# A change to a kernel

A Trainium2 kernel in Tile. Each change is traced through the code before it is run; then its result is given, and at the end why.

## The inputs

From the reference program:

~~~python
kernel_name = 'mk_prb_d2_jaxref_r4_e6f30c'
~~~

The reference program's inputs, by name, type and shape:

~~~text
L0_attn_x: float32 [8, 512, 256]
L0_attn_Wq: float32 [256, 1024]
L0_attn_bq: float32 [1024]
L0_attn_Wk: float32 [256, 1024]
L0_attn_bk: float32 [1024]
L0_attn_Wv: float32 [256, 1024]
L0_attn_bv: float32 [1024]
L0_attn_Wo: float32 [1024, 256]
L0_attn_bo: float32 [256]
L0_ffn_weight_int8: int8 [256, 256]
L0_ffn_weight_scale: float32 [256, 1]
L0_ffn_bias: float32 [256]
L1_attn_compare_left: float32 [256, 64]
L1_attn_compare_right: float32 [256, 64]
L1_attn_threshold: float32 [1]
L1_attn_gate_bias: float32 [1]
L1_ffn_W_r: float32 [256, 256]
L1_ffn_W_k: float32 [256, 256]
L1_ffn_W_v: float32 [256, 256]
L1_ffn_mu_r: float32 [256]
L1_ffn_mu_k: float32 [256]
~~~

## The kernel

This version passes the check below.

~~~python
from contextlib import ExitStack
import concourse.bass as bass
import concourse.tile as tile
from concourse import mybir
from concourse.masks import make_causal_mask, make_identity
from concourse._compat import with_exitstack
F32 = mybir.dt.float32
BF16 = mybir.dt.bfloat16
I8 = mybir.dt.int8
AF = mybir.ActivationFunctionType
ALU = mybir.AluOpType
AX = mybir.AxisListType
PSUM = bass.MemoryType.PSUM
P = 128
B, S, D = 8, 512, 256
H, L = 16, 64
NT = S // P
NK = D // P
NG = H // 4
NP = H // 2
KC = 64
WARM = 13
LN_EPS = 1e-5
Q_EPS = 1e-5
MASKED = -8e9
BIG = 3.0e38
Q = 32
NH = NP // 4
UNITS = ((15,), (14, 0), (13, 1), (12, 2), (11, 3), (10, 4), (9, 5), (8, 6), (7,))
RUNS = (UNITS[0:2], UNITS[2:4], UNITS[4:6], UNITS[6:8], UNITS[8:9])
PLACE = {i: n for n, i in enumerate(i for us in UNITS for i in us)}
BIAS = 2 * S
TURNS = BIAS + 3 * NP
ROUND = 12582912.0
@with_exitstack
def two_layers(
    ctx: ExitStack, tc, x, turns, Wq, Wk, Wv, Wo, w8, rows, sides, second, gates, out,
):
    nc = tc.nc
    const = ctx.enter_context(tc.tile_pool(name="const", bufs=1))
    big = ctx.enter_context(tc.tile_pool(name="big", bufs=2))
    small = ctx.enter_context(tc.tile_pool(name="small", bufs=8))
    xpool = ctx.enter_context(tc.tile_pool(name="xpool", bufs=1))
    far = ctx.enter_context(tc.tile_pool(name="far", bufs=1, space=bass.MemoryType.DRAM))
    ps = ctx.enter_context(tc.tile_pool(name="ps", bufs=8, space=PSUM))
    def bank(name):
        return ps.tile([P, S], F32, tag="b", name=name)
    def whole(name, columns=S):
        t = big.tile([P, NK * (S + 1)], F32, tag="big", name=name)
        return t[:, : NK * columns].rearrange("p (k n) -> p k n", k=NK)
    def tokens(b):
        return x[b].rearrange("(t p) c -> p t c", p=P)
    def output_tile(name):
        return xpool.tile([P, NT, D], F32, tag="x1", name=name, bufs=3)
    x1_far = [far.tile([P, NT * D], F32, name=f"x1f_{b}") for b in range(B - 1)]
    xn_far = [far.tile([P, 4, NK * S // 4], F32, name=f"xnf_{b}") for b in range(B)]
    def load_x(b, parts=1):
        t = xpool.tile([P, NT, D], F32, tag="x", name=f"x_{b}")
        for h in range(parts):
            rows = slice(h * NT // parts, (h + 1) * NT // parts)
            nc.sync.dma_start(t[:, rows, :], tokens(b)[:, rows, :])
        return t
    cs = const.tile([P, TURNS], F32, name="cs")
    wqkv = [const.tile([P, NG, NK, 4 * L], F32, name=f"w{n}") for n in "qkv"]
    def load_group(which, g, n=1):
        nc.sync.dma_start(wqkv[which][:, g : g + n], (Wq, Wk, Wv)[which][:, g : g + n])
    x_next = [load_x(0, 2)]
    load_group(0, 0)
    load_group(1, 0)
    nc.sync.dma_start(cs, turns)
    load_group(0, 1)
    load_group(1, 1)
    load_group(2, 0, 2)
    load_group(1, 2, 2)
    ident = const.tile([P, P], F32, name="ident")
    make_identity(nc, ident)
    warm = bank("warm")
    for _ in range(WARM):
        nc.tensor.matmul(warm[:, :P], ident, ident, start=True, stop=True)
    cmask = const.tile([P, S], F32, name="cmask")
    nc.gpsimd.memset(cmask, 0.0)
    for j in range(4):
        own = cmask[j * Q : j * Q + Q, S - Q :]
        nc.gpsimd.affine_select(
            out=own, in_=own, compare_op=ALU.is_ge, fill=MASKED, base=0,
            pattern=[[-1, Q]], channel_multiplier=1,
        )
    mhalf = const.tile([P, NT], F32, name="mhalf")
    nc.gpsimd.memset(mhalf, -0.5)
    crl = const.tile([P, NK, 2 * KC], F32, name="crl")
    w2 = wqkv[1].rearrange("p g k n -> p (g k n)")[:, : 3 * NK * D].rearrange(
        "p (j k n) -> p j k n", j=3, k=NK
    )
    gs = const.tile([P, 2 * NK + 2], F32, name="gs")
    nmus = const.tile([P, 2 * NK], F32, name="nmus")
    tg = gs[:, 2 * NK :]
    w8b = const.tile([P, NK, D], BF16, name="w8b")
    rw = const.tile([P, 3, D], F32, name="rw")
    bob = rw[:, 1, :]
    xs = const.tile([P, 2], F32, name="xs")
    def load_second():
        nc.scalar.dma_start(crl, sides.rearrange("(k p) n -> p k n", p=P))
        nc.scalar.dma_start(gs, gates)
    def spread_second():
        nc.vector.tensor_scalar(crl[:, :, :KC], crl[:, :, :KC], 1.0 / D**0.5, None, ALU.mult)
        nc.vector.tensor_scalar(nmus, gs[:, : 2 * NK], -1.0, 1.0, ALU.mult, ALU.add)
    def statistics(src, name, parts=1, power=True):
        st = small.tile([P, NT, 6], F32, tag="st", name=f"st_{name}", bufs=2)
        mv = small.tile([P, NT, 2], F32, tag="mv", name=f"mv_{name}", bufs=2)
        ve = small.tile([P, NT], F32, tag="ve", name=f"ve_{name}", bufs=2)
        rstd = small.tile([P, NT], F32, tag="rstd", name=f"rstd_{name}", bufs=2)
        for h in range(parts):
            rows = slice(h * NT // parts, (h + 1) * NT // parts)
            for t in range(NT)[rows]:
                nc.vector.bn_stats(st[:, t, :], src[:, t, :])
            for t in range(NT)[rows]:
                nc.vector.bn_aggr(mv[:, t, :], st[:, t, :])
            if power:
                nc.vector.tensor_scalar(ve[:, rows], mv[:, rows, 1], LN_EPS, None, ALU.add)
                nc.gpsimd.tensor_tensor(rstd[:, rows], ve[:, rows], mhalf[:, rows], ALU.pow)
        if power:
            return mv, rstd
        def later():
            nc.vector.tensor_scalar(ve, mv[:, :, 1], LN_EPS, None, ALU.add)
            nc.gpsimd.tensor_tensor(rstd, ve, mhalf, ALU.pow)
            return mv, rstd
        return later
    def normalise(src, dst, stats, engine=None):
        mv, rstd = stats
        for t in range(NT):
            (engine or nc.vector).tensor_scalar(
                dst[:, t, :], src[:, t, :], mv[:, t, 0:1], rstd[:, t : t + 1],
                ALU.subtract, ALU.mult,
            )
    x1s = {}
    def fetch_output(b, dst):
        x1s[b] = dst
        nc.sync.dma_start(dst.rearrange("p t n -> p (t n)"), x1_far[b])
    def fetch_input(b, r):
        r_ = r.rearrange("p (a n) -> p a n", a=4)
        for m in range(4):
            nc.sync.dma_start(r_[bass.ts(m, Q)], xn_far[b][:, m].rearrange("(a k) n -> k a n", a=4))
        return r
    def round_input(r):
        nc.gpsimd.tensor_scalar(r, r, xs[:, 1:2], ROUND, ALU.mult, ALU.add)
    def clip(r, xq):
        nc.vector.tensor_scalar(
            xq.rearrange("p (n a r) -> p n a r", a=4, r=Q), r.rearrange("p (a n r) -> p n a r", a=4, r=Q),
            -ROUND, -128.0, ALU.add, ALU.max,
        )
        nc.vector.tensor_scalar(xq, xq, 127.0, 127.0, ALU.min, ALU.min)
    def add_quantised(b, half, xq, u):
        rows = slice(2 * half, 2 * half + 2)
        acc = bank(f"acc_{b}_{half}").rearrange("p (j n) -> p j n", j=2)
        xq_ = xq.rearrange("p (k n) -> p k n", k=NK)
        for j in range(2):
            for k in range(NK):
                nc.tensor.matmul(
                    acc[:, j, :], xq_[:, k, bass.ts(2 * half + j, P)], w8b[:, k, :],
                    start=(k == 0), stop=(k == NK - 1),
                )
        u = u.rearrange("p (j n) -> p j n", j=2)
        for j in range(2):
            nc.vector.scalar_tensor_tensor(
                u[:, j, :], acc[:, j, :], xs[:, 0:1], rw[:, 0, :], ALU.mult, ALU.mult
            )
        nc.gpsimd.tensor_tensor(x1s[b][:, rows, :], x1s[b][:, rows, :], u, ALU.add)
    xns, xts, mixed, lr, pcs, sums = {}, {}, {}, {}, {}, {}
    def norm(b, dst):
        xns[b] = dst
        stats = statistics(x1s[b], f"b{b}")
        return lambda: normalise(x1s[b], dst, stats)
    def turn_input(b, dst):
        nc.vector.memset(dst[:, :, 0:1], 0.0)
        for k in range(NK):
            pb = bank(f"pyt_{b}_{k}")
            for t in range(NT):
                nc.tensor.transpose(
                    pb[:, bass.ts(t, P)], xns[b][:, t, bass.ts(k, P)], ident
                )
            nc.scalar.copy(dst[:, k, 1:], pb)
        xts[b] = dst
    def sides_of(b, one, two):
        pb = bank(f"plr_{b}")
        for k in range(NK):
            nc.tensor.matmul(
                pb, crl[:, k, :], xts[b][:, k, 1:], start=(k == 0), stop=(k == NK - 1)
            )
        nc.scalar.copy(one, pb)
        nc.sync.dma_start(two[:KC, :], one[KC:, :])
        nc.sync.dma_start(two[KC:, :], one[:KC, :])
        lr[b] = one, two
    first_sides = wqkv[0].rearrange("p g k n -> p (g k n)")[:, : 2 * S].rearrange(
        "p (t s) -> p t s", t=2
    )
    with ExitStack() as c0:
        c0.enter_context(tc.manual_schedule())
        def pool(name, bufs, **kw):
            return c0.enter_context(tc.tile_pool(name=name, bufs=bufs, **kw))
        work = pool("work", 1)
        qk = pool("qk", 4)
        prob = pool("prob", 4)
        attp = pool("att", 4)
        away = pool("away", 2, space=bass.MemoryType.DRAM)
        def line(name):
            return work.tile([P, S], F32, tag="w", name=name, bufs=2)
        wo = work.tile([P, NP, D], F32, name="wo")
        rest = {}
        def load_rest():
            rest[0] = work.tile([P, NK, D // 4], mybir.dt.int32, tag="xq", name="w8i")
            for dst, src in (
                (wo, Wo.rearrange("(c p) n -> p c n", p=P)),
                (rest[0], w8.rearrange("(k p) n -> p k n", p=P)),
                (rw, rows.to_broadcast([P, 3 * D]).rearrange("p (r n) -> p r n", r=3)),
            ):
                nc.scalar.dma_start(dst, src)
        def spread_rest():
            nc.vector.tensor_copy(w8b, rest.pop(0).bitcast(I8))
        xnT = {}
        amax = work.tile([P, B], F32, name="amax")
        normed, seen = {}, {}
        def look_at(b, power=True):
            xt = x_next.pop(0)
            seen[b] = xt, statistics(xt, f"a{b}", parts=2 if b == 0 else 1, power=power)
        def norm_input(b, engine=None):
            xt, stats = seen.pop(b)
            normalise(xt, xt, stats() if callable(stats) else stats, engine)
            normed[b] = xt
        def greatest_of(b):
            nc.vector.tensor_reduce(
                amax[:, b : b + 1], normed[b], AX.XY, ALU.max, apply_absolute_value=True
            )
        def prepare(b):
            norm_input(b)
            greatest_of(b)
        def turned_input(b):
            t = big.tile([P, NK * (S + 1)], F32, tag="big", name=f"xnT_{b}")[:, : NK * S]
            xnT[b] = t.rearrange("p (a k n) -> p k a n", a=4, k=NK)
            return t
        def turn_x(b):
            xn = normed.pop(b)
            t = work.tile([P, 4, NK, NT, Q], F32, tag="xnl", name=f"xs_{b}")
            for k in range(NK):
                nc.vector.transpose(
                    t[:, :, k].rearrange("p m t r -> p t m r"),
                    xn[:, :, bass.ts(k, P)].rearrange("p t (m q) -> p t m q", m=4),
                )
            nc.sync.dma_start(
                xn_far[b], t.rearrange("p m k t r -> p m (k t r)")
            )
            fetch_input(b, turned_input(b))
        def keep_input(b):
            flat = kept.pop(b).rearrange("p (a n) -> p a n", a=4)
            for m in range(4):
                nc.sync.dma_start(
                    xn_far[b][:, m].rearrange("(a k) n -> k a n", a=4), flat[bass.ts(m, Q)]
                )
        kept = {}
        def transpose_x(b):
            xn = normed.pop(b)
            kept[b] = turned_input(b)
            for k in range(NK):
                pb = bank(f"pxt_{b}_{k}")
                for t in range(NT):
                    nc.tensor.transpose(
                        pb[:, bass.ts(t, P)], xn[:, t, bass.ts(k, P)], ident
                    )
                nc.scalar.copy(
                    xnT[b][:, k].rearrange("p a (t r) -> p t a r", r=Q),
                    pb.rearrange("p (t a r) -> p t a r", a=4, r=Q),
                )
            if b > 0:
                keep_input(b)
        spread = {}
        def greatest():
            m = small.tile([P, 1], F32, tag="m", name="m", bufs=1)
            nc.vector.tensor_reduce(m, amax, AX.X, ALU.max)
            spread[0] = line("mm")[:, :P]
            nc.vector.tensor_copy(spread[0], m.to_broadcast([P, P]))
        def scale_of_x():
            pb = bank("pmax")
            nc.tensor.transpose(pb[:, :P], spread.pop(0), ident)
            g = small.tile([P, 1], F32, tag="g", name="g", bufs=1)
            nc.vector.tensor_reduce(g, pb[:, :P], AX.X, ALU.max)
            nc.vector.tensor_scalar(xs[:, 0:1], g, 1.0 / 127.0, Q_EPS, ALU.mult, ALU.max)
            nc.vector.reciprocal(xs[:, 1:2], xs[:, 0:1])
        atts = {}
        def fetch(b):
            x1s[b] = output_tile(f"x1_{b}")
            nc.sync.dma_start(x1s[b], tokens(b))
        def add_biases(b):
            for t in range(NT):
                nc.gpsimd.tensor_tensor(x1s[b][:, t, :], x1s[b][:, t, :], bob, ALU.add)
        products = {}
        def output_product(at, half):
            pw = bank(f"pw_{at}_{half}").rearrange("p (j n) -> p j n", j=2)
            for j in range(2):
                tok = bass.ts(2 * half + j, P)
                for p in range(4):
                    nc.tensor.matmul(
                        pw[:, j, :], atts[at, p][:, tok], wo[:, 4 * (at % NH) + p, :],
                        start=(p == 0), stop=(p == 3),
                    )
            products[at, half] = pw
        def add_output(at, half):
            b, g = divmod(at, NH)
            rows = slice(2 * half, 2 * half + 2)
            nc.vector.tensor_tensor(
                x1s[b][:, rows, :], products.pop((at, half)), x1s[b][:, rows, :], ALU.add
            )
            if g == NH - 1 and half == 1 and b < B - 1:
                nc.sync.dma_start(x1_far[b], x1s[b].rearrange("p t n -> p (t n)"))
        def finish(at):
            for half in range(2):
                output_product(at, half)
                add_output(at, half)
        heads_of, vs = {}, {}
        evicted, stores = {}, {}
        def project_qk(at, which):
            b, g = divmod(at, NG)
            w = wqkv[which]
            l, y = (
                prob.tile([P, 2, S], F32, tag="p", name=f"{tag}_{at}_{which}") if at == 1 else
                work.tile([P, 2, S], F32, tag=tag, name=f"{tag}_{at}_{which}", bufs=2) for tag in "ly"
            )
            for t in range(2):
                pb = bank(f"pq_{at}_{which}_{t}")
                for k in range(NK):
                    nc.tensor.matmul(
                        pb.rearrange("p (t a r) -> p t a r", a=4, r=Q), w[:, g, k, bass.ts(t, P)],
                        xnT[b][:, k].rearrange("p a (t r) -> p t a r", r=Q),
                        start=(k == 0), stop=(k == NK - 1),
                    )
                bias = BIAS + which * NP + 2 * g + t
                nc.scalar.activation(l[:, t, :], pb, AF.Identity, bias=cs[:, bias : bias + 1])
            for n in range(4):
                nc.sync.dma_start(y[bass.ts(n ^ 1, Q)], l[bass.ts(n, Q)])
            evicted[at, which] = l, y
        def turn_qk(at, which):
            turn_own(at, which)
            turn_other(at, which)
        def times(dst, src, first):
            table = cs[:, first : first + S]
            nc.vector.tensor_tensor(
                dst, src, table[:, None, :].to_broadcast([P, 2, S]), ALU.mult
            )
        def turn_own(at, which):
            h = qk.tile([P, 2, S], F32, tag=f"h{which}", name=f"h_{at}_{which}")
            times(h, evicted[at, which][0], 0)
            heads_of[at, which] = h
        def turn_other(at, which, engine=None):
            _, y = evicted.pop((at, which))
            h = heads_of[at, which]
            times(y, y, S)
            (engine or nc.gpsimd).tensor_tensor(h, h, y, ALU.add)
        def project_v(at, halves=(0, 1)):
            b, g = divmod(at, NH)
            if 0 in halves:
                stores[at] = away.tile([4, P, NT * P], F32, tag="v", name=f"va_{at}")
            for half in halves:
                v = work.tile([P, 4, 2, P], F32, tag="v", name=f"v_{at}_{half}", bufs=2)
                for j in range(2):
                    pb = bank(f"pv_{at}_{half}_{j}")
                    for k in range(NK):
                        nc.tensor.matmul(
                            pb.rearrange("p (g n) -> p g n", g=2),
                            xnT[b][:, k, 2 * half + j],
                            wqkv[2][:, 2 * g : 2 * g + 2, k, :],
                            start=(k == 0), stop=(k == NK - 1),
                        )
                    nc.scalar.copy(v[:, :, j, :], pb.rearrange("p (r n) -> p r n", r=4))
                nc.sync.dma_start(
                    stores[at][:, :, half * 2 * P : half * 2 * P + 2 * P].rearrange("r p n -> p r n"),
                    v.rearrange("p r t n -> p r (t n)"),
                )
        def load_v(at):
            there = stores.pop(at)
            vs[at] = work.tile([P, 4, NT, P], F32, tag="vr", name=f"vr_{at}")
            for j in range(4):
                nc.sync.dma_start(
                    vs[at][j * Q : j * Q + Q].rearrange("p c t n -> p c (t n)"),
                    there[j].rearrange("(c k) n -> k c n", c=4),
                )
        scored, chances, turned, sums_of, weighed = {}, {}, {}, {}, {}
        def scores(at, run):
            for us in RUNS[run]:
                banks = [bank(f"sc_{at}_{us[0]}_{e}") for e in range(2)]
                col = 0
                for i in us:
                    n = Q * (i + 1)
                    scored[at, i] = [b[:, col : col + n] for b in banks]
                    for j in range(4):
                        q, k = (heads_of[2 * at + j // 2, which] for which in range(2))
                        for e in range(2):
                            rows = slice(e * L, e * L + L)
                            nc.tensor.matmul(
                                scored[at, i][e][j * Q : j * Q + Q, :],
                                q[rows, j % 2, bass.ts(i, Q)], k[rows, j % 2, :n],
                                start=True, stop=True,
                            )
                    col += n
        def soften(at, run):
            if at not in sums_of:
                sums_of[at] = [
                    small.tile([P, 2 * len(PLACE)], F32, tag=f"{n}16", name=f"{n}_{at}", bufs=2)
                    for n in ("nm", "sm", "rs")
                ]
            nm, sm, _ = sums_of[at]
            for us in RUNS[run]:
                if (at, run) == (last, 0):
                    p = qk.tile([P, 2, S], F32, tag="h0", name=f"p_{at}_{us[0]}")
                elif (at, run) == (0, len(RUNS) - 1):
                    p = work.tile([P, 2, S], F32, tag="xnl", name=f"p_{at}_{us[0]}")
                else:
                    p = prob.tile([P, 2, S], F32, tag="p", name=f"p_{at}_{us[0]}")
                col = 0
                for i in us:
                    n = Q * (i + 1)
                    chances[at, i] = p[:, :, col : col + n]
                    for e, sc in enumerate(scored.pop((at, i))):
                        c = 2 * PLACE[i] + e
                        nc.vector.tensor_tensor_reduce(
                            p[:, e, col : col + n], sc, cmask[:, S - n :], -1.0 / L**0.5, BIG,
                            ALU.add, ALU.min, nm[:, c : c + 1],
                        )
                        nc.scalar.activation(
                            p[:, e, col : col + n], p[:, e, col : col + n], AF.Exp,
                            bias=nm[:, c : c + 1], scale=-1.0, accum_out=sm[:, c : c + 1],
                        )
                    col += n
        def divide(at, run, on_act=False):
            _, sm, rs = sums_of[at]
            for us in RUNS[run]:
                first = 2 * PLACE[us[0]]
                which = slice(first, first + 2 * len(us))
                nc.vector.reciprocal(rs[:, which], sm[:, which])
                for i in us:
                    for e in range(2):
                        c = 2 * PLACE[i] + e
                        p = chances[at, i][:, e, :]
                        if on_act and us is RUNS[run][-1]:
                            nc.scalar.activation(p, p, AF.Copy, scale=rs[:, c : c + 1])
                        else:
                            nc.gpsimd.tensor_scalar(p, p, rs[:, c : c + 1], 1.0, ALU.mult, ALU.mult)
        def pitch(c):
            return NT * 4 - 4 * c - 1
        def turn(at, run):
            if at not in turned:
                turned[at] = [
                    prob.tile([P, 2, 4 * pitch(c) + 1, Q], F32, tag=f"t{c}", name=f"t_{at}_{c}", bufs=1)
                    for c in range(NT)
                ]
            for i in (i for us in RUNS[run] for i in us):
                p = chances.pop((at, i))
                for c in range(i // 4 + 1):
                    n = min(4, i + 1 - 4 * c)
                    at_ = i - 4 * c
                    nc.vector.transpose(
                        turned[at][c][:, :, at_ : at_ + (n - 1) * pitch(c) + 1 : pitch(c), :],
                        p[:, :, c * P : c * P + n * Q].rearrange("p e (c n) -> p e c n", n=Q),
                    )
        half = S // Q // 2
        by_turns = [0, *(i for n in range(1, half - 1) for i in (n, 2 * half - 1 - n)), half - 1, half, 2 * half - 1]
        def weigh(at):
            t = turned.pop(at)
            banks = [bank(f"av_{at}_{j}") for j in range(4)]
            for i in by_turns:
                c, m = divmod(i, 4)
                for j in range(4):
                    rows = slice(j * Q, j * Q + Q)
                    for e in range(2):
                        nc.tensor.matmul(
                            banks[j][e * L : e * L + L, i * Q :],
                            vs[at][rows, c, m, bass.ts(e, L)],
                            t[c][rows, e, m * pitch(c) + m : m * pitch(c) + NT * 4 - 4 * c, :],
                            start=(i == by_turns[0]), stop=(i == by_turns[-1]),
                        )
            weighed[at] = banks
        def keep_weighed(at):
            g = at % NH
            for j, av in enumerate(weighed.pop(at)):
                atts[at, j] = attp.tile([P, S], F32, tag="att", name=f"att_{at}_{j}")
                bv = BIAS + 2 * NP + 4 * g + j
                nc.scalar.activation(atts[at, j], av, AF.Identity, bias=cs[:, bv : bv + 1])
        cuts = {}
        def cut(pool_, shape, tag, n, length=NT * D):
            t = pool_.tile(shape, F32, tag=tag, name=f"cut_{tag}", bufs=1)
            axes = " ".join("abcd"[: len(shape) - 1])
            t = t.rearrange(f"p {axes} -> p ({axes})")
            cuts[tag] = [t[:, k * length : (k + 1) * length] for k in range(n)]
        def by_tokens(t):
            return t.rearrange("p (t n) -> p t n", t=NT)
        late = {}
        def fetch_late(b):
            if b < B - 1:
                tag, k = {2: ("vr", 0), 3: ("vr", 1), 4: ("t1", 0), 5: ("t1", 1), 6: ("t2", 0)}[b]
                fetch_output(b, by_tokens(cuts[tag][k]))
            if b > 2:
                late[b] = fetch_input(b, cuts["wo"][b % 2])
        def round_late(b):
            round_input(late[b])
        def clip_late(b):
            xq = work.tile([P, NK * S], BF16, tag="xq", name=f"xq_{b}")
            clip(late.pop(b), xq)
            return xq
        def complete(b, xq):
            for half in range(2):
                add_quantised(b, half, xq, line(f"u_{b}_{half}"))
        def mix_before(b, s):
            mx = work.tile([P, NK, S], F32, tag="yl"[s], name=f"mix_{b}_{s}", bufs=2)
            for k in range(NK):
                nc.scalar.activation(
                    mx[:, k, :], xts[b][:, k, :S], AF.Copy,
                    scale=nmus[:, s * NK + k : s * NK + k + 1],
                )
            mixed[b, s] = mx
        def mix_own(b, s):
            mx = mixed[b, s]
            for k in range(NK):
                if b > 1 and s == 0:
                    own = line(f"own_{b}_{k}")
                    nc.scalar.activation(
                        own, xts[b][:, k, 1:], AF.Copy, scale=gs[:, s * NK + k : s * NK + k + 1]
                    )
                    nc.gpsimd.tensor_tensor(mx[:, k, :], mx[:, k, :], own, ALU.add)
                    continue
                nc.vector.scalar_tensor_tensor(
                    mx[:, k, :], xts[b][:, k, 1:], gs[:, s * NK + k : s * NK + k + 1], mx[:, k, :],
                    ALU.mult, ALU.add,
                )
        def compare(b):
            one, two = lr.pop(b)
            es = [qk.tile([P, 2, S], F32, tag="h0", name=f"e_{b}_{n}") for n in range(2)]
            nm = small.tile([P, NT], F32, tag="nm4", name=f"nm4_{b}", bufs=2)
            nb = small.tile([P, NT], F32, tag="nb4", name=f"nb4_{b}", bufs=2)
            sm = small.tile([P, NT], F32, tag="sm4", name=f"sm4_{b}", bufs=2)
            rs = small.tile([P, NT], F32, tag="rs4", name=f"rs4_{b}", bufs=2)
            cs_ = [bank(f"c_{b}_{i}") for i in range(NT)]
            for i in range(NT):
                left, right = (one, two) if i % 2 == 0 else (two, one)
                rows = slice(i % 2 * KC, i % 2 * KC + KC)
                nc.tensor.matmul(
                    cs_[i], left[rows, bass.ts(i, P)], right[rows, :], start=True, stop=True
                )
            for i, c in enumerate(cs_):
                nc.vector.tensor_reduce(nm[:, i : i + 1], c, AX.X, ALU.max, negate=True)
                if i % 2:
                    two_ = slice(i - 1, i + 1)
                    nc.vector.tensor_scalar(
                        nb[:, two_], nm[:, two_], tg[:, 1:2], tg[:, 1:2], ALU.subtract, ALU.add
                    )
            moves = []
            for i, c in enumerate(cs_):
                e = es[i // 2][:, i % 2, :]
                nc.scalar.activation(
                    e, c, AF.Exp, bias=nb[:, i : i + 1], accum_out=sm[:, i : i + 1]
                )
                nc.vector.scalar_tensor_tensor(
                    e, c, tg[:, 0:1], e, ALU.is_gt, ALU.mult
                )
                if i % 2 and by_squares(b):
                    moves.append(turn_squares(b, i // 2, es[i // 2]))
            nc.vector.reciprocal(rs, sm)
            pcs[b], sums[b] = moves or es, rs
        def key(b):
            xk = mixed.pop((b, 1))
            kk = prob.tile([P, NK, S], F32, tag="p", name=f"kk_{b}")
            for m in range(NK):
                pb = bank(f"pk_{b}_{m}")
                for k in range(NK):
                    nc.tensor.matmul(
                        pb, w2[:, 1, k, bass.ts(m, P)], xk[:, k, :],
                        start=(k == 0), stop=(k == NK - 1),
                    )
                nc.scalar.activation(kk[:, m, :], pb, AF.Relu)
                nc.gpsimd.tensor_tensor(kk[:, m, :], kk[:, m, :], kk[:, m, :], ALU.mult)
            return kk
        def gate(b):
            xr = mixed.pop((b, 0))
            r = prob.tile([P, NT, D], F32, tag="p", name=f"gate_{b}")
            for half in range(2):
                pb = bank(f"pg_{b}_{half}").rearrange("p (j n) -> p j n", j=2)
                for j in range(2):
                    for k in range(NK):
                        nc.tensor.matmul(
                            pb[:, j, :], xr[:, k, bass.ts(2 * half + j, P)], w2[:, 0, k, :],
                            start=(k == 0), stop=(k == NK - 1),
                        )
                nc.scalar.activation(r[:, 2 * half : 2 * half + 2, :], pb, AF.Sigmoid)
            return r
        def value(b, half, r, kk):
            rows = slice(2 * half, 2 * half + 2)
            pb = bank(f"pvv_{b}_{half}").rearrange("p (j n) -> p j n", j=2)
            for j in range(2):
                for k in range(NK):
                    nc.tensor.matmul(
                        pb[:, j, :], kk[:, k, bass.ts(2 * half + j, P)], w2[:, 2, k, :],
                        start=(k == 0), stop=(k == NK - 1),
                    )
            nc.vector.tensor_tensor(r[:, rows, :], pb, r[:, rows, :], ALU.mult)
            nc.gpsimd.tensor_tensor(r[:, rows, :], r[:, rows, :], x1s[b][:, rows, :], ALU.add)
        def by_squares(b):
            return 0 < b < B - 1
        def turn_squares(b, n, e):
            there = qk.tile([P, 4, 2, Q, NT], F32, tag="h1", name=f"stc_{b}_{n}")
            for i in range(2):
                nc.vector.transpose(
                    there[:, :, i].rearrange("p m q c -> p c m q"),
                    e[:, i, :].rearrange("p (c m k) -> p c m k", c=NT, m=4),
                )
            between = away.tile([Q, 4, 2, 4, Q * NT], F32, tag="sq", name=f"sq_{b}_{n}")
            for a in range(4):
                nc.sync.dma_start(
                    between[:, :, :, a].rearrange("k m i x -> k (m i) x"),
                    there[bass.ts(a, Q)].rearrange("k m i q c -> k (m i) (q c)"),
                )
            def move():
                here = qk.tile([P, 2, 4, Q * NT], F32, tag="h1", name=f"ptc_{b}_{n}")
                for m in range(4):
                    nc.sync.dma_start(
                        here[bass.ts(m, Q)].rearrange("k i a x -> k (i a x)"),
                        between[:, m].rearrange("k i a x -> k (i a x)"),
                    )
                return here.rearrange("p i a (q c) -> p i c (a q)", c=NT)
            return move
        def turn_chances(b):
            es = pcs.pop(b)
            pt = [qk.tile([P, 2, NT, P], F32, tag="h1", name=f"ptc_{b}_{n}") for n in range(2)]
            for i in range(NT):
                tr = bank(f"trc_{b}_{i}").rearrange("p (m n) -> p m n", m=NT)
                for m in range(NT):
                    nc.tensor.transpose(tr[:, m, :], es[i // 2][:, i % 2, bass.ts(m, P)], ident)
                if i % 2 == 0:
                    nc.scalar.copy(pt[i // 2][:, i % 2], tr)
                else:
                    nc.vector.tensor_copy(pt[i // 2][:, i % 2], tr)
            return pt
        def end(b, ats, pt, r, y):
            rs, xn = sums[b], xns[b]
            for at in ats:
                po = bank(f"po_{b}_{at}").rearrange("p (j n) -> p j n", j=2)
                for j in range(2):
                    for m in range(NT):
                        nc.tensor.matmul(
                            po[:, j, :], pt[at // 2][:, j, m], xn[:, m, :],
                            start=(m == 0), stop=(m == NT - 1),
                        )
                for j in range(2):
                    i = at + j
                    nc.vector.scalar_tensor_tensor(
                        y[:, i, :], po[:, j, :], rs[:, i : i + 1], r[:, i, :],
                        ALU.mult, ALU.add,
                    )
                    if b == B - 1:
                        nc.sync.dma_start(out[b].rearrange("(t p) c -> p t c", p=P)[:, i, :], y[:, i, :])
                if b < B - 1:
                    nc.sync.dma_start(
                        out[b].rearrange("(t p) c -> p t c", p=P)[:, at : at + 2, :], y[:, at : at + 2, :]
                    )
        last = B * NH - 1
        def project(at, which):
            for half in range(2):
                project_qk(2 * at + half, which)
        look_at(0)
        prepare(0)
        transpose_x(0)
        project_qk(0, 0)
        turn_own(0, 0)
        project_qk(0, 1)
        x_next.append(load_x(1))
        turn_other(0, 0)
        turn_own(0, 1)
        project_qk(1, 0)
        turn_other(0, 1)
        look_at(1, power=False)
        turn_own(1, 0)
        project_qk(1, 1)
        load_group(0, 2, 2)
        turn_own(1, 1)
        turn_other(1, 0, nc.vector)
        turn_other(1, 1, nc.vector)
        project_v(0)
        norm_input(1, nc.gpsimd)
        project_qk(2, 1)
        keep_input(0)
        load_group(2, 2, 2)
        scores(0, 0)
        soften(0, 0)
        turn_own(2, 1)
        scores(0, 1)
        project_qk(2, 0)
        soften(0, 1)
        divide(0, 0)
        turn_other(2, 1)
        turn_own(2, 0)
        greatest_of(1)
        turn(0, 0)
        divide(0, 1, on_act=True)
        turn_other(2, 0)
        project_qk(3, 1)
        load_v(0)
        scores(0, 2)
        project_qk(3, 0)
        soften(0, 2)
        transpose_x(1)
        turn_own(3, 1)
        divide(0, 2)
        turn_other(3, 1)
        turn(0, 1)
        scores(0, 3)
        project_v(1, (0,))
        soften(0, 3)
        scores(0, 4)
        soften(0, 4)
        project_v(1, (1,))
        turn_qk(3, 0)
        divide(0, 3, on_act=True)
        divide(0, 4)
        turn(0, 2)
        x_next.append(load_x(2))
        turn(0, 3)
        project(2, 1)
        for at in range(1, last):
            b, g = divmod(at, NH)
            two = at + 2 <= last
            if g == 0 and b < B - 1:
                fetch(b)
            scores(at, 0)
            turn(at - 1, 4)
            soften(at, 0)
            if at == last - 3:
                scale_of_x()
            weigh(at - 1)
            keep_weighed(at - 1)
            if at == 1:
                load_rest()
                load_second()
                fetch(0)
            turn_qk(2 * at + 2, 1)
            load_v(at)
            if at in (last - 3, last - 2):
                s_ = at - last + 3
                fetch_output(s_, output_tile(f"x1e_{s_}"))
                xnl = fetch_input(s_, work.tile([P, NK * S], F32, tag="xnl", name=f"xnl_{s_}"))
            divide(at, 0)
            turn_qk(2 * at + 3, 1)
            if at == last - 2:
                first_norm = norm(0, xpool.tile([P, NT, D], F32, tag="x", name="yn_0"))
            scores(at, 1)
            soften(at, 1)
            turn(at, 0)
            if at == 2:
                look_at(2)
            elif at == 4:
                spread_rest()
                spread_second()
            elif g == 1 and 1 <= b < B - 2:
                look_at(b + 2)
            divide(at, 1)
            if at == last - 1:
                first_norm()
            project(at + 1, 0)
            if at in (last - 3, last - 2):
                round_input(xnl)
            scores(at, 2)
            soften(at, 2)
            turn_qk(2 * at + 2, 0)
            turn(at, 1)
            if at in (last - 3, last - 2):
                xq = work.tile([P, NK * S], BF16, tag="xq", name=f"xq_{s_}")
                clip(xnl, xq)
            divide(at, 2)
            if at == 2:
                prepare(2)
            elif g == 1 and 1 <= b < B - 2:
                prepare(b + 2)
            if g == 0 and b < B - 1:
                turn_x(b + 1)
                if b + 2 < B:
                    x_next.append(load_x(b + 2))
            if at == last - 1:
                turn_qk(2 * at + 3, 0)
            if at == 1:
                nc.gpsimd.tensor_tensor(bob, bob, rw[:, 2, :], ALU.add)
                add_biases(0)
            project_v(at + 1)
            if at == last - 1:
                break
            scores(at, 3)
            soften(at, 3)
            turn_qk(2 * at + 3, 0)
            turn(at, 2)
            divide(at, 3)
            scores(at, 4)
            soften(at, 4)
            if at in (last - 3, last - 2):
                for half in range(2):
                    add_quantised(s_, half, xq, line(f"u_{s_}_{half}"))
            finish(at - 1)
            turn(at, 3)
            if two:
                project(at + 2, 1)
            divide(at, 4)
            if g == 0 and b < B - 1:
                add_biases(b)
            if at == last - 4:
                greatest()
        at = last
        scores(at - 1, 3)
        soften(at - 1, 3)
        nc.sync.dma_start(w2, second.rearrange("j (k p) n -> p j k n", p=P))
        turn(at - 1, 2)
        divide(at - 1, 3)
        scores(at - 1, 4)
        soften(at - 1, 4)
        output_product(at - 2, 0)
        scores(at, 0)
        soften(at, 0)
        add_output(at - 2, 0)
        divide(at - 1, 4)
        output_product(at - 2, 1)
        turn_input(0, whole("yt_0", S + 1))
        for s in (1, 0):
            mix_before(0, s)
        turn(at - 1, 3)
        turn(at - 1, 4)
        add_output(at - 2, 1)
        fetch(B - 1)
        divide(at, 0)
        scores(at, 1)
        soften(at, 1)
        weigh(at - 1)
        for s in (1, 0):
            mix_own(0, s)
        stats_1 = statistics(x1s[1], "b1")
        divide(at, 1)
        keep_weighed(at - 1)
        load_v(at)
        late[2] = fetch_input(2, work.tile([P, NK * S], F32, tag="xnl", name="xnl_2"))
        add_biases(B - 1)
        turn(at, 0)
        scores(at, 2)
        soften(at, 2)
        sides_of(0, first_sides[:, 0, :], first_sides[:, 1, :])
        turn(at, 1)
        divide(at, 2)
        scores(at, 3)
        soften(at, 3)
        for half in range(2):
            output_product(at - 1, half)
        turn(at, 2)
        divide(at, 3)
        for half in range(2):
            add_output(at - 1, half)
        scores(at, 4)
        soften(at, 4)
        turn(at, 3)
        divide(at, 4)
        kk = key(0)
        turn(at, 4)
        r = gate(0)
        round_late(2)
        weigh(at)
        xq = clip_late(2)
        keep_weighed(at)
        cut(work, [P, 4, NT, P], "vr", 2)
        fetch_late(2)
        cut(prob, [P, 2, 4 * pitch(0) + 1, Q], "t0", 3)
        xns[1] = by_tokens(cuts["t0"][1])
        normalise(x1s[1], xns[1], stats_1)
        for half in range(2):
            value(0, half, r, kk)
        compare(0)
        finish(at)
        held = {}
        for b in range(B):
            if b == 0:
                cut(prob, [P, 2, 4 * pitch(1) + 1, Q], "t1", 2)
                cut(prob, [P, 2, 4 * pitch(2) + 1, Q], "t2", 1)
                cut(work, [P, NP, D], "wo", 2)
            if b + 3 < B:
                fetch_late(b + 3)
            y = work.tile([P, NT, D], F32, tag="v", name=f"y_{b}", bufs=2)
            if b > 0:
                compare(b)
                kk = key(b)
            if b > 1:
                end(b - 1, (0,), *held[b - 1])
                if b + 1 < B:
                    normal = norm(b + 1, by_tokens(cuts["t0"][(b + 1) % 3]))
                end(b - 1, (2,), *held.pop(b - 1))
            if by_squares(b):
                pt = [move() for move in pcs.pop(b)]
            if b > 1 and b + 1 < B:
                normal()
            if b > 0 and b + 2 < B:
                xq = clip_late(b + 2)
            if b > 0:
                r = gate(b)
            if b + 1 < B:
                turn_input(b + 1, whole(f"yt_{b + 1}", S + 1))
            if b == 0 or b == B - 1:
                pt = turn_chances(b)
            if b + 2 < B:
                complete(b + 2, xq)
            if b + 1 < B:
                sides_of(
                    b + 1, *(attp.tile([P, S], F32, tag="att", name=f"lr_{b + 1}_{n}") for n in range(2))
                )
                mix_before(b + 1, 1)
                mix_own(b + 1, 1)
            if b > 0:
                for half in range(2):
                    value(b, half, r, kk)
            if b + 1 < B:
                mix_before(b + 1, 0)
            if b + 3 < B:
                round_late(b + 3)
            if b + 1 < B:
                mix_own(b + 1, 0)
            if by_squares(b):
                held[b] = pt, r, y
            else:
                end(b, (0,), pt, r, y)
                if b == 0:
                    normal = norm(b + 2, by_tokens(cuts["t0"][(b + 2) % 3]))
                end(b, (2,), pt, r, y)
                if b == 0:
                    normal()
def _layouts(i):
    import numpy as np
    def groups(a):
        return np.asarray(a).reshape(NK, P, NG, 4 * L).transpose(1, 2, 0, 3)
    def heads(a, n):
        return np.asarray(a).reshape(n, H, L // 2, 2).transpose(0, 1, 3, 2).reshape(n, H * L)
    def cols(a):
        return np.asarray(a).reshape(-1, P).T
    def side(names, axis):
        return np.concatenate([np.asarray(i[n]) for n in names], axis=axis)
    angle = np.arange(S, dtype=np.float32)[None, :] * (
        np.float32(1.0)
        / np.float32(10000.0) ** (np.float32(2.0) * np.arange(L // 2, dtype=np.float32) / np.float32(L))
    )[:, None]
    return {
        "x": i["L0_attn_x"],
        "turns": np.concatenate(
            [np.tile(np.cos(angle), (4, 1)),
             np.tile(np.concatenate([-np.sin(angle), np.sin(angle)]), (2, 1)),
             cols(heads(i["L0_attn_bq"], 1)), cols(heads(i["L0_attn_bk"], 1)), cols(i["L0_attn_bv"])],
            axis=1,
        ),
        "Wq": groups(heads(i["L0_attn_Wq"], D)), "Wk": groups(heads(i["L0_attn_Wk"], D)),
        "Wv": groups(i["L0_attn_Wv"]), "Wo": i["L0_attn_Wo"],
        "w8": np.ascontiguousarray(np.asarray(i["L0_ffn_weight_int8"]).T).view(np.int32),
        "rows": np.concatenate(
            [np.asarray(i[n]).reshape(1, D) for n in ("L0_ffn_weight_scale", "L0_ffn_bias", "L0_attn_bo")],
            axis=1,
        ),
        "sides": side(("L1_attn_compare_left", "L1_attn_compare_right"), 1),
        "second": np.stack([np.asarray(i[f"L1_ffn_W_{n}"]).T for n in "rkv"]),
        "gates": np.concatenate(
            [cols(i["L1_ffn_mu_r"]), cols(i["L1_ffn_mu_k"]),
             np.tile(side(("L1_attn_threshold", "L1_attn_gate_bias"), 0).reshape(1, 2), (P, 1))],
            axis=1,
        ),
    }
def kernel(**inputs):
    import numpy as np
    import concourse.bacc as bacc
    from concourse.bass_utils import run_bass_kernel_spmd
    nc = bacc.Bacc("TRN2", target_bir_lowering=False, num_devices=1)
    arrays, args = {}, []
    for name, a in _layouts(inputs).items():
        a = np.ascontiguousarray(a)
        arrays[f"in_{name}"] = a
        args.append(
            nc.dram_tensor(f"in_{name}", a.shape, mybir.dt.from_np(a.dtype), kind="ExternalInput").ap()
        )
    args.append(nc.dram_tensor("out_0", (B, S, D), F32, kind="ExternalOutput").ap())
    with tile.TileContext(nc) as tc:
        two_layers(tc, *args)
    r = run_bass_kernel_spmd(nc, [arrays], core_ids=[0])
    return r.results[0]["out_0"]
~~~

## The check

Each version is built for the chip and then run in the instruction-level simulator with its race detector on. The run must end, and the outputs must be finite and agree with the reference within bounds. A version can fail by a data race, a semaphore race, a deadlock, NaN or inf, wrong values, a read of memory that it has not written, or a refusal by the build. The simulator fills memory that was never written with NaN and refuses most reads of bytes that still belong to an earlier tile. Tile gives a tile its slot at its first write; tiles of one tag take their slots in the order in which the code first writes them, while other ready work may be reordered; a deadlock over slots is found when the kernel is built. The race detector takes semaphore waits and drains, with what follows from them, as order. Queue order serves between TensorE's matmuls and transposes, except in the row-tile case below; on another engine it does not order a compute instruction's write after an earlier compute instruction's read, whatever the distance. It also counts as data races, when nothing orders them, two engines on one PSUM bank and 32-partition quadrant, reads included; two matmuls from different row tiles of one tiling mode into one bank and quadrant; and two Pool instructions in which different Q7 cores both read or both write the same 16 partitions, the cores being counted from each operand's start partition. A wait on an engine's compute instruction covers its earlier compute instructions. Most reads of SBUF or PSUM bytes last written under another tensor's name are refused, padding included.

## Change 1, to the kernel above

~~~diff
--- before.py
+++ after.py
@@ -233,12 +233,15 @@
         def prepare(b):
             norm_input(b)
             greatest_of(b)
+        whole_input = {}
         def turned_input(b):
             t = big.tile([P, NK * (S + 1)], F32, tag="big", name=f"xnT_{b}")[:, : NK * S]
-            xnT[b] = t.rearrange("p (a k n) -> p k a n", a=4, k=NK)
+            whole_input[b] = t
+            xnT[b] = t.rearrange("p (k a n) -> p k a n" if b < 3 else "p (a k n) -> p k a n", a=4, k=NK)
             return t
         def turn_x(b):
             xn = normed.pop(b)
+            turned_input(b)
             t = work.tile([P, 4, NK, NT, Q], F32, tag="xnl", name=f"xs_{b}")
             for k in range(NK):
                 nc.vector.transpose(
@@ -248,27 +251,21 @@
             nc.sync.dma_start(
                 xn_far[b], t.rearrange("p m k t r -> p m (k t r)")
             )
-            fetch_input(b, turned_input(b))
         def keep_input(b):
-            flat = kept.pop(b).rearrange("p (a n) -> p a n", a=4)
             for m in range(4):
-                nc.sync.dma_start(
-                    xn_far[b][:, m].rearrange("(a k) n -> k a n", a=4), flat[bass.ts(m, Q)]
-                )
-        kept = {}
+                for k in range(NK):
+                    nc.sync.dma_start(
+                        xn_far[b][:, m].rearrange("(a q) (k n) -> k q a n", a=4, k=NK)[k],
+                        xnT[b][bass.ts(m, Q), k],
+                    )
         def transpose_x(b):
             xn = normed.pop(b)
-            kept[b] = turned_input(b)
+            turned_input(b)
             for k in range(NK):
-                pb = bank(f"pxt_{b}_{k}")
+                pb = bank(f"pxt_{b}_{k}").rearrange("p (a t r) -> p a t r", a=4, t=NT)
                 for t in range(NT):
-                    nc.tensor.transpose(
-                        pb[:, bass.ts(t, P)], xn[:, t, bass.ts(k, P)], ident
-                    )
-                nc.scalar.copy(
-                    xnT[b][:, k].rearrange("p a (t r) -> p t a r", r=Q),
-                    pb.rearrange("p (t a r) -> p t a r", a=4, r=Q),
-                )
+                    nc.tensor.transpose(pb[:, :, t], xn[:, t, bass.ts(k, P)], ident)
+                nc.scalar.copy(xnT[b][:, k], pb.rearrange("p a t r -> p a (t r)"))
             if b > 0:
                 keep_input(b)
         spread = {}
@@ -759,6 +756,8 @@
             divide(at, 1)
             if at == last - 1:
                 first_norm()
+            if g == 0 and 1 < b < B - 2:
+                turn_x(b + 1)
             project(at + 1, 0)
             if at in (last - 3, last - 2):
                 round_input(xnl)
@@ -774,18 +773,24 @@
                 prepare(2)
             elif g == 1 and 1 <= b < B - 2:
                 prepare(b + 2)
-            if g == 0 and b < B - 1:
-                turn_x(b + 1)
+            if g == 0 and 1 < b < B - 1:
+                if b == B - 2:
+                    turn_x(b + 1)
+                fetch_input(b + 1, whole_input[b + 1])
                 if b + 2 < B:
                     x_next.append(load_x(b + 2))
             if at == last - 1:
-                turn_qk(2 * at + 3, 0)
+                turn_own(2 * at + 3, 0)
+                turn_other(2 * at + 3, 0, nc.vector)
             if at == 1:
                 nc.gpsimd.tensor_tensor(bob, bob, rw[:, 2, :], ALU.add)
                 add_biases(0)
             project_v(at + 1)
             if at == last - 1:
                 break
+            if at == 2:
+                transpose_x(2)
+                x_next.append(load_x(3))
             scores(at, 3)
             soften(at, 3)
             turn_qk(2 * at + 3, 0)
@@ -881,19 +886,18 @@
             if b + 3 < B:
                 fetch_late(b + 3)
             y = work.tile([P, NT, D], F32, tag="v", name=f"y_{b}", bufs=2)
+            if b == 1:
+                xq = clip_late(b + 2)
             if b > 0:
                 compare(b)
                 kk = key(b)
+            if b > 1 and b + 1 < B:
+                normal()
             if b > 1:
-                end(b - 1, (0,), *held[b - 1])
-                if b + 1 < B:
-                    normal = norm(b + 1, by_tokens(cuts["t0"][(b + 1) % 3]))
-                end(b - 1, (2,), *held.pop(b - 1))
+                end(b - 1, (0, 2), *held.pop(b - 1))
             if by_squares(b):
                 pt = [move() for move in pcs.pop(b)]
-            if b > 1 and b + 1 < B:
-                normal()
-            if b > 0 and b + 2 < B:
+            if b > 1 and b + 2 < B:
                 xq = clip_late(b + 2)
             if b > 0:
                 r = gate(b)
@@ -918,6 +922,8 @@
                 round_late(b + 3)
             if b + 1 < B:
                 mix_own(b + 1, 0)
+            if b > 0 and b + 2 < B:
+                normal = norm(b + 2, by_tokens(cuts["t0"][(b + 2) % 3]))
             if by_squares(b):
                 held[b] = pt, r, y
             else:
~~~

### Trace

1. The diff in order.
- `turned_input` stores the flat tile in `whole_input[b]`, and `xnT[b]` is k-major for b < 3 and a-major otherwise (tag `big`, 2 slots).
- `turn_x` calls `turned_input` itself and no longer fetches.
- `keep_input` makes 8 DMAs into `xn_far[b]` from `xnT[b]`.
- `transpose_x` writes the PSUM bank as (a t r) and evicts it with contiguous runs; it drops `kept`.
- In the loop, `turn_x(b+1)` moves before `project(at+1, 0)` for b = 2..5. It stays late for b = 6, and `fetch_input` stays late. Batch 2 goes through `transpose_x(2)` at `at == 2`.
- At `last - 1` the rotated add goes to VectorE.
- In the tail loop, clip for b == 1 is earlier, `normal()` comes before `end`, the two `end` calls merge, and `norm(b+2)` moves to the end of the iteration.

2. Layout of the k-major view. The flat tile has 1024 columns, and `(k a n)` with k=2, a=4 gives n=128. The matmuls read `xnT[b][:, k]` as [P,4,128], split into (t r), and `xnT[b][:, k, 2 * half + j]` as [P,128]. Both index by name, so either stride order serves. Which batches get which writer? `transpose_x` runs for 0, 1, 2 (all b < 3), and `fetch_input` for 3..7 writes `p (a n)` with n = (k, 128), which is the a-major view. They match.

3. `transpose_x`. `pb[:, :, t]` is [P,4,32] with step 128 between a and step 1 inside. Output column q = 32a + r of the transpose is token 128t + q and lands at bank column 128a + 32t + r. The largest is 384+96+31 = 511, so the tile covers the 512 fp32 of one bank. The copy reads (a, (t r)) and writes `xnT[b][:, k]` in the same order. The old code wrote the same logical element. The data is fp32, so the pairing rule the Trainium skill gives in its PSUM page for 1- and 2-byte transposes does not bear. The four transposes share a bank and each may clear its bits, but bits are cleared and not data, and nothing accumulates there.

4. Is a 3-D output accepted for a transpose? It holds 128 elements for 128 identity columns. `weigh` already gives a 2-D output to a 3-D moving operand, so the matmul path counts elements rather than matching ranks. Nothing printed shows a stricter test in `transpose`. This remains the one build-side doubt.

5. `keep_input`. `xn_far[b][:, m]` is [128, 256]; as `(a q) (k n) -> k q a n` it is [2,32,4,128], and `[k]` gives [32,4,128]. The source `xnT[b][bass.ts(m, Q), k]` is [32,4,128]. Element (32a+q, m, 128k+n) receives xnT[32m+q, k, a, n]. The old line put flat[32m+q, a, 128k+n] there, the same value. The partition comes from dim 0 only. All 4·2 pieces cover the tensor, so the later `fetch_input(0/1/2)` reads written bytes. `keep_input(0)` is still called explicitly, and batches 1 and 2 come through `if b > 0`.

6. Order for batch 2. At at=2 (b=1, g=0): `look_at(2)`, `prepare(2)`, `project_v(3)`, `transpose_x(2)`, `load_x(3)`, later `project(4, 1)`, whose `project_qk(8, 1)` reads xnT[2]. Its writer comes first. Slot: xnT_2 takes the one of xnT_0, last read by `project_v(1)` and `keep_input(0)` before the loop. `load_x(3)` reuses the single `x` slot after the transposes read x_2. `look_at(3)` at at=3 pops x_3. The queue `x_next` never holds an extra entry: at=4 loads x_4, at=6 x_5, at=8 x_6, at=10 x_7.

7. Order for batches 3..7. At at=4, `turn_x(3)` pops normed[3] from `prepare(3)` at at=3. `turned_input(3)` makes the tile without writing, and its first write is `fetch_input` after `turn_qk(10, 0)`. No other `big` tile lies between. It takes xnT_1's slot, last read by `project_v(3)` at at=2. The first reader is `project(6, 1)`, later in at=4. Last trip at=12: the condition 1 < b < 6 is false, so `turn_x(7)` runs inside the late block before its fetch.

8. Tag `xnl`, one slot. Could the earlier `turn_x` meet `xnl_0`? At at=12, `xnl_0` is fetched, rounded and clipped, and only then is xs_7 written. At at=10, xs_6 has its DMA out before xnl_0 of at=12. At at=4 the slot was last p_0_7, read by `turn(0, 4)` in at=1. There is no cycle.

9. PSUM at at=2: two new banks from 8. Preceding project_v banks are evicted by ScalarE in order, the score banks by VectorE, and no `weigh` or `output_product` bank is outstanding. The PE transposes need VectorE's `prepare(2)`, issued earlier. The sync queue's `keep_input` waits on ScalarE copies that need no later DMA. A slot deadlock does not arise.

10. `turn_other(2 * at + 3, 0, nc.vector)`: SBUF operands starting at partition 0, the same h and y; the form is already used for batch 0. It closes.

11. Tail, clip at b=1. late[3] is fetched at the head of b=0 (`wo` cut 1) and rounded near its end. `clip_late(3)` writes the `xq` slot, whose previous content was read by `complete(2)` at b=0. For b=1 the second condition `b > 1` is false, so there is one pop only. `complete(3, xq)` follows. late[4] is popped at b=2.

12. Tail, norm. b=0: norm(2) and normal() as before. The end of b=1 runs norm(3, t0[0]), and x1s[3] was completed in b=1. b=2 calls normal(), then `end(1)` reads xns[1] = t0[1], then `turn_input(3)` reads xns[3]. b=3: normal() writes xns[4] = t0[1], whose reader `end(1)` came in b=2; `end(2)` reads t0[2]. Last: b=5 runs norm(7), b=6 normal(), and b=7 calls none. Could norm change a dictionary entry still needed? It sets xns[b+2] only, while `end(b-1)` and `end(b)` use smaller indices. The `mv` and `rstd` tags have two slots and one pending set.

13. Merged `end(b - 1, (0, 2), ...)` performs the same matmuls, and `move()` still follows it, so the `h1` slots of the previous `here` tiles are released before the new ones are written. `y` uses two `v` slots in the same order.

14. Weighing: index maps agree on both layouts, every moved read has an earlier writer, and slot order has no cycle. The riskiest new access is the strided transpose output `pb[:, :, t]`, closed by the matching `p a t r -> p a (t r)` read, with only its acceptance by the builder not shown. The forecast is a pass.

Verdict before the run: it passes the check (chance of passing: 83 in 100).

### Result

The version passed the check.

## Why change 1 passed

A near version deadlocked:

~~~text
DeadlockException: Deadlock detected!
Tile xs_7_7524 (needed by I-7525, InstStreamTranspose from kernel.py::247) is waiting for a slot of tag 'xnl' of pool 'work' (bufs=1); all of that tag's slots are held by xnl_0_7429.
Tile sc_12_9_0_7663 (needed by I-7665, InstMatmult from kernel.py::393) is waiting for a slot of tag 'b' of pool 'ps' (bufs=8); all of that tag's slots are held by pv_13_0_0_7644, pv_13_0_1_7648, pv_13_1_0_7654, pv_13_1_1_7658, sc_12_10_0_7575, sc_12_10_1_7576, sc_12_11_0_7557, sc_12_11_1_7558.
If the tiles on a line above must be live at the same time, raise bufs= for their tag or give some of them another tag.
  line 984, in kernel: with tile.TileContext(nc) as tc:
~~~

From that version to this one:

~~~diff
--- before.py
+++ after.py
@@ -757,5 +757,5 @@
             if at == last - 1:
                 first_norm()
-            if g == 0 and 1 < b < B - 1:
+            if g == 0 and 1 < b < B - 2:
                 turn_x(b + 1)
             project(at + 1, 0)
@@ -775,4 +775,6 @@
                 prepare(b + 2)
             if g == 0 and 1 < b < B - 1:
+                if b == B - 2:
+                    turn_x(b + 1)
                 fetch_input(b + 1, whole_input[b + 1])
                 if b + 2 < B:
~~~

Tag `xnl` of pool `work` has one slot, and at `at == 12` (`last - 3`, b = 6, g = 0) two tiles want it. `xnl_0` is filled by `fetch_input`, rounded after `project(at + 1, 0)`, and last read by `clip(xnl, xq)` on VectorE. `xs_7` is first written by `nc.vector.transpose` in `turn_x(7)`.

The near version's `1 < b < B - 1` admitted b = 6 to the early call, ahead of the rounding and the clip. The transpose then needed the slot that only the later clip frees. The message says so: `xs_7` waits, `xnl_0` holds.

The bank line follows from this. `sc_12_10` and `sc_12_11` fill four banks and their first reader is `soften` on VectorE, placed after the stuck transpose. The four `pv_13` banks likely wait on ScalarE copies behind that softening. That makes eight.

Here `1 < b < B - 2` stops the early call at b = 5, and `if b == B - 2: turn_x(b + 1)` puts batch 7 after the clip. For b = 2 to 5 no `xnl` fetch exists, so the early call is harmless. The deciding rule comes from the message, the stated slot rule and the kernel's `tc.manual_schedule()`: a slot is needed at the first write, and where an engine's written order is fixed, a write that waits for a slot which only a later instruction on the same engine frees (here `clip` on VectorE) deadlocks.

On a chip. No chip run of this version is shown, and a pass in the simulator leaves that open.

The trace in hindsight. The forecast was right. Step 8 decided it: at `at == 12` `xnl_0` is "fetched, rounded and clipped, and only then is xs_7 written"; step 7 had placed that trip in the late block because 1 < b < 6 excludes b = 6. Step 4's doubt, whether the builder accepts the strided `pb[:, :, t]` as a transpose output, rested on unprinted code; the pass settles it for build and simulator. Step 14 ranked that operand as riskiest, though the near version shows the `xnl` order was the tighter place.

To carry over. When a call that first writes a tile of a one-slot tag is moved earlier in a loop, check each trip, especially those under special conditions, for another tile of that tag whose last reader now comes later in the code.
